# A change to a kernel

A Trainium2 kernel in Tile. Each change is traced through the code before it is run; then its result is given, and at the end why.

## The inputs

From the reference program:

~~~python
kernel_name = 'mk_conv_preact_d2_conv_nhwc192_62bd21'
~~~

The reference program's inputs, by name, type and shape:

~~~text
x: float32 [8, 56, 56, 192]
L0_conv_p_w: float32 [576, 192]
L0_conv_p_b: float32 [576]
L0_conv_q_w: float32 [576, 192]
L0_conv_q_b: float32 [576]
L0_conv_v_w: float32 [576, 192]
L0_conv_v_b: float32 [576]
L0_conv_o_w: float32 [192, 576]
L0_conv_o_b: float32 [192]
L0_conv_slope: float32 [1, 576]
L0_conv_t1_w0: float32 [32, 1]
L0_conv_t1_b0: float32 [32]
L0_conv_t1_ws: float32 [3, 32, 32]
L0_conv_t1_bs: float32 [3, 32]
L0_conv_t1_wo: float32 [576, 32]
L0_conv_t1_bo: float32 [576]
L0_conv_t2_w0: float32 [32, 1]
L0_conv_t2_b0: float32 [32]
L0_conv_t2_ws: float32 [3, 32, 32]
L0_conv_t2_bs: float32 [3, 32]
L0_conv_t2_wo: float32 [576, 32]
L0_conv_t2_bo: float32 [576]
L1_conv_W_in: float32 [768, 192]
L1_conv_conv_w: float32 [384, 1, 3, 3]
L1_conv_conv_b: float32 [384]
L1_conv_x_proj_weight: float32 [8, 44, 384]
L1_conv_dt_projs_weight: float32 [8, 384, 12]
L1_conv_dt_projs_bias: float32 [8, 384]
L1_conv_A_logs: float32 [3072, 16]
L1_conv_Ds: float32 [3072]
L1_conv_ln_w: float32 [384]
L1_conv_ln_b: float32 [384]
L1_conv_W_out: float32 [192, 384]
~~~

## The kernel

This version passes the check below. Parts that the changes do not touch are left out, as marked.

~~~python
from contextlib import ExitStack
import numpy as np
import concourse.bacc as bacc
import concourse.bass as bass
import concourse.tile as tile
from concourse import mybir
from concourse._compat import with_exitstack
from concourse.bass_utils import run_bass_kernel_spmd
from concourse.masks import make_identity
F32 = mybir.dt.float32
AF = mybir.ActivationFunctionType
ALU = mybir.AluOpType
PSUM = bass.MemoryType.PSUM
DRAM = bass.MemoryType.DRAM
IN_TURN = mybir.DependencyInfo(mybir.DependencyClass.Sync, mybir.DependencyReason.DATA)
HW = 56
L = HW * HW
C = 192
CP = 96
NT = 7
T = L // NT
RT = T // HW
D1 = 576
DC = 72
NCH = D1 // DC
LAGS = 2 * HW - 1
RPE = 32
LAMBDA = 0.95
DI = 384
NB = DI // 128
K = 8
N = 16
HN = N // 2
R = 12
XR = 64
W = 127
NG = -(-L // (4 * W))
DIRS = {
# ... lines 39 to 48 left out
def conv_kernel(ctx: ExitStack, tc: tile.TileContext, a: dict, out: bass.AP):
    nc = tc.nc
    B = out.shape[0]
    const = ctx.enter_context(tc.tile_pool(name="const", bufs=1))
    small = ctx.enter_context(tc.tile_pool(name="small", bufs=2))
    dram = ctx.enter_context(tc.tile_pool(name="dram", bufs=1, space=DRAM))
    def load(name, pool=const):
        t = pool.tile(list(a[name].shape), F32, name=name, tag=name)
        nc.sync.dma_start(t, a[name])
        return t
    ident = const.tile([128, 128], F32, name="ident")
    make_identity(nc, ident)
    gmat = load("gmat")
    eps = const.tile([128, 1], F32, name="eps")
    nc.vector.memset(eps, 1e-5)
    gstat = const.tile([CP, B, 2, 2], F32, name="gstat")
    x1d = [dram.tile([CP, 2, L], F32, name=f"x1d{b}") for b in range(B)]
    def group_stats(src, mean, rstd, ps_pool, tag):
        st = small.tile([CP, 2, NT, 6], F32, name="gst")
        mv = small.tile([CP, 2, 2], F32, name="gmv")
# ... lines 69 to 72 left out
        pm = ps_pool.tile([CP, 2], F32, name="pm", tag=tag)
        nc.tensor.matmul(pm, gmat, mv[:, :, 0], start=True, stop=True)
        nc.vector.tensor_copy(mean, pm)
        dv = small.tile([CP, 2], F32, name="gdv")
# ... lines 77 to 79 left out
        pv = ps_pool.tile([CP, 2], F32, name="pv", tag=tag)
        nc.tensor.matmul(pv, gmat, dv, start=True, stop=True)
        sd = small.tile([CP, 2], F32, name="gsd")
        nc.scalar.activation(sd, pv, AF.Sqrt, bias=eps[:CP])
        nc.vector.reciprocal(rstd, sd)
    with ExitStack() as l0:
        w0 = l0.enter_context(tc.tile_pool(name="w0", bufs=1))
        big = l0.enter_context(tc.tile_pool(name="big", bufs=1))
        two = l0.enter_context(tc.tile_pool(name="two", bufs=2))
        ps = l0.enter_context(tc.tile_pool(name="ps", bufs=2, space=PSUM))
        po_pool = l0.enter_context(tc.tile_pool(name="po", bufs=1, space=PSUM))
        wq, wv, wp, wo = (load(n, w0) for n in ("q_wT", "v_wT", "p_wT", "o_wT"))
        qb, vb, pb = (load(n, w0) for n in ("q_b", "v_b", "p_b"))
        ob = load("o_b", w0)
        ad = dram.tile([2, D1, LAGS], F32, name="ad")
        td = dram.tile([2, HW, D1, HW], F32, name="td")
        with tc.tile_pool(name="rpe", bufs=1) as rp:
# ... lines 97 to 100 left out
            zero = rp.tile([DC, HW - 1], F32, name="zero")
            nc.vector.memset(zero, 0.0)
            decay = rp.tile([DC, NCH, LAGS], F32, name="decay")
# ... lines 104 to 114 left out
            for ax, t in enumerate(("t1", "t2")):
                m = {n: load(f"{t}_{n}", rp) for n in ("w0", "b0", "ws", "bs", "wo", "bo")}
                r = rp.tile([RPE, LAGS], F32, name="r0", bufs=2)
                nc.scalar.activation(r, lags, AF.Relu, bias=m["b0"], scale=m["w0"])
                for i in range(3):
                    pr = ps.tile([RPE, LAGS], F32, name="pr", tag="proj")
                    nc.tensor.matmul(pr, m["ws"][:, i, :], r, start=True, stop=True)
                    r = rp.tile([RPE, LAGS], F32, name="r0", bufs=2)
                    nc.scalar.activation(r, pr, AF.Relu, bias=m["bs"][:, i : i + 1])
                am = rp.tile([DC, NCH, LAGS], F32, name="am", bufs=2)
                for ch in range(NCH):
                    pa = ps.tile([DC, LAGS], F32, name="pa", tag="proj")
# ... lines 127 to 136 left out
        lh = [big.tile([120, DC, HW], F32, name=f"lh{i}") for i in range(2)]
        rh = [big.tile([120, DC, HW], F32, name=f"rh{i}") for i in range(2)]
        for t in lh + rh:
            nc.gpsimd.memset(t[32:64], 0.0)
        for b in range(B):
            acc = big.tile([CP, 2, L], F32, name="acc")
            for c in range(2):
                nc.sync.dma_start(acc[:, c, :], a["x"][b, c])
            mean = small.tile([CP, 2], F32, name="mean0")
            rstd = small.tile([CP, 2], F32, name="rstd0")
            group_stats(acc, mean, rstd, ps, "proj")
            xn = big.tile([CP, 2, L], F32, name="xn")
# ... lines 149 to 153 left out
            def project(w, bias, ch, t, name):
                pp = ps.tile([DC, T], F32, name="pp", tag="proj")
# ... lines 156 to 163 left out
                s = two.tile([DC, T], F32, name=name)
                nc.scalar.activation(s, pp, AF.Silu, bias=bias[:, ch : ch + 1])
                return s
            for ch in range(NCH):
# ... lines 168 to 170 left out
                qv = two.tile([DC, L], F32, name="qv")
# ... lines 172 to 175 left out
                for g in range(8):
                    pt = ps.tile([HW, 7, DC], F32, name="pt", tag="turn")
# ... lines 178 to 185 left out
                for g in range(8):
                    pt = ps.tile([HW, 7, DC], F32, name="pt", tag="turn")
# ... lines 188 to 192 left out
                o = big.tile([HW, DC, HW], F32, name="o")
                for g in range(DC // 9):
                    pz = ps.tile([HW, 9, HW], F32, name="pz", tag="toep")
                    for i in range(9):
                        d = g * 9 + i
                        nc.tensor.matmul(pz[:, i, :], lt[:, d, :], rt[:, d, :], start=True, stop=True)
                    if g % 2:
                        nc.vector.tensor_copy(o[:, g * 9 : g * 9 + 9, :], pz)
                    else:
                        nc.scalar.copy(o[:, g * 9 : g * 9 + 9, :], pz)
                for t in range(NT):
                    p = project(wp, pb, ch, t, "p")
                    pt = ps.tile([DC, T], F32, name="pt", tag="turn")
                    for i in range(RT):
                        nc.tensor.transpose(
                            pt[:, i * HW : (i + 1) * HW], o[:, :, t * RT + i], ident[:HW, :HW]
                        )
                    g = two.tile([DC, T], F32, name="g")
                    nc.vector.tensor_mul(g, p, pt)
                    po = po_pool.tile([CP, 2, 512], F32, name="po")
                    for c in range(2):
                        nc.tensor.matmul(
                            po[:, c, :T], wo[:, ch, c * CP : (c + 1) * CP], g, start=True, stop=True
                        )
                    sl_ = slice(t * T, (t + 1) * T)
                    nc.vector.tensor_add(acc[:, :, sl_], acc[:, :, sl_], po[:, :, :T])
            group_stats(acc, gstat[:, b, :, 0], gstat[:, b, :, 1], ps, "proj")
            nc.sync.dma_start(x1d[b], acc)
    w1 = ctx.enter_context(tc.tile_pool(name="w1", bufs=1))
    cw, cb, lnw, lnb, pxb = (load(n, w1) for n in ("conv_w", "conv_b", "ln_w", "ln_b", "px_bias"))
    diag = load("diag", w1)
    an = load("A_logs", w1)
    anf = an.rearrange("p k d n -> p (k d n)")
    nc.scalar.activation(anf, anf, AF.Exp)
    nc.vector.tensor_scalar(anf, anf, -1.0, None, ALU.mult)
    ds = load("Ds", w1)
    dsum = w1.tile([128, NB], F32, name="dsum")
    nc.vector.tensor_reduce(
        dsum, ds.rearrange("p k d -> p d k"), mybir.AxisListType.X, ALU.add
    )
    xod = [[dram.tile([128, NB, L], F32, name=f"xo{b}_{o}") for o in range(3)] for b in range(B)]
    xcd = [dram.tile([128, NB, L], F32, name=f"xc{b}") for b in range(B)]
    ytd = [dram.tile([K, L, DI], F32, name=f"yt{b}") for b in range(B)]
    def halves(t):
        return t.rearrange("p d (h w) -> p d h w", w=HW)
    for b in range(B):
        def normed(pool, t):
            x1 = pool.tile([CP, 2, T], F32, name="x1")
            nc.sync.dma_start(x1, x1d[b][:, :, t * T : (t + 1) * T])
            xn = pool.tile([CP, 2, T], F32, name="x1n")
            for c in range(2):
                nc.vector.tensor_scalar(
                    xn[:, c], x1[:, c], gstat[:, b, c, 0:1], gstat[:, b, c, 1:2], ALU.subtract, ALU.mult
                )
            return x1, xn
        with ExitStack() as st:
            one = st.enter_context(tc.tile_pool(name="prep1", bufs=1))
            pre = st.enter_context(tc.tile_pool(name="prep", bufs=2))
            pm = st.enter_context(tc.tile_pool(name="pp", bufs=4, space=PSUM))
            win = one.tile([CP, 2, 2 * DI], F32, name="win")
            nc.sync.dma_start(win, a["W_inT"])
            xp = [one.tile([128, HW + 2, HW + 2], F32, name=f"xp{d}") for d in range(NB)]
            dg = one.tile([128, NB, 9, 128], F32, name="dg")
            for d in range(NB):
                for edge in (xp[d][:, 0, :], xp[d][:, HW + 1, :], xp[d][:, :, 0], xp[d][:, :, HW + 1]):
                    nc.gpsimd.memset(edge, 0.0)
                for j in range(9):
                    nc.vector.tensor_scalar(
                        dg[:, d, j, :], ident, cw[:, d, j : j + 1], None, ALU.mult
                    )
            for t in range(NT):
                _, xn = normed(pre, t)
                for d in range(NB):
                    pp = pm.tile([128, T], F32, name="pp")
# ... lines 267 to 274 left out
            xc = one.tile([128, NB, L], F32, name="xc")
            xcv = xc.rearrange("p d (h w) -> p d h w", w=HW)
            for t in range(NT):
                for d in range(NB):
                    pc = pm.tile([128, RT, HW], F32, name="pc", tag="pp")
# ... lines 280 to 295 left out
                for o in range(2):
                    xo = pre.tile([128, NB, T], F32, name=f"xo{o}")
                    for par in range(2):
# ... lines 299 to 302 left out
                        if o:
                            nc.gpsimd.tensor_copy(dst, src)
                        else:
                            nc.vector.tensor_copy(dst, src)
                    nc.sync.dma_start(xod[b][o][:, :, t * T : (t + 1) * T], xo)
            xct = xcv.rearrange("p d h w -> p d w h")
            for t in range(NT):
                xo = pre.tile([128, NB, T], F32, name="xo2", tag="xo0")
                for par in range(2):
                    src = xct[:, :, t * RT + par : (t + 1) * RT : 2, :]
                    dst = halves(xo)[:, :, par::2, :]
                    if par:
                        nc.gpsimd.tensor_copy(dst, src[:, :, :, ::-1])
                    else:
                        nc.vector.tensor_copy(dst, src)
                nc.sync.dma_start(xod[b][2][:, :, t * T : (t + 1) * T], xo)
        with ExitStack() as st:
            one = st.enter_context(tc.tile_pool(name="scan1", bufs=1))
            pre = st.enter_context(tc.tile_pool(name="front", bufs=2))
            blk = st.enter_context(tc.tile_pool(name="blk", bufs=5))
            hp = st.enter_context(tc.tile_pool(name="hp", bufs=4))
            cbp = st.enter_context(tc.tile_pool(name="cbp", bufs=3))
            cdp = st.enter_context(tc.tile_pool(name="cdp", bufs=3, space=DRAM))
            pb = st.enter_context(tc.tile_pool(name="pb", bufs=3, space=PSUM))
            pmisc = st.enter_context(tc.tile_pool(name="pmisc", bufs=1, space=PSUM))
            pyp = st.enter_context(tc.tile_pool(name="pyp", bufs=1, space=PSUM))
            das = [one.tile([128, 2, HN, W + 1], F32, name=f"da{i}") for i in range(4)]
            for t in das:
                nc.gpsimd.memset(t[:, :, :, 0], 0.0)
            yps = pyp.tile([W, 2, 2, 128], F32, name="yps")
            st.enter_context(tc.manual_schedule())
            weights = {}
            class Group:
                def __init__(self, k, g):
                    self.k, self.g = k, g
                    self.place, self.o, self.rev = DIRS[k]
                    self.nch = 4 if g < L // (4 * W) else 1
                    self.n = self.nch * W
                    u0 = g * 4 * W
                    self.m = min(self.n, L - u0)
                    self.p0 = L - u0 - self.m if self.rev else u0
                    self.ns = (self.nch + 1) // 2
                    self.ncs = self.nch // self.ns
                    self.w2 = self.ncs * W
                    self.cb, self.dut, self.bd = [], [], []
                    self.tag = "" if self.nch > 1 else "_last"
                def load(self):
                    if self.g == 0:
                        xpw = pre.tile([128, NB, XR], F32, name="xpw")
                        nc.sync.dma_start(xpw, a["x_proj"][:, :, self.k, :])
                        dtw = pre.tile([R + 1, DI], F32, name="dtw")
                        nc.sync.dma_start(dtw, a["dt_w"][:, self.k, :])
                        weights[self.k] = xpw, dtw
                    n, m = self.n, self.m
                    self.xs = pre.tile([128, NB, n], F32, name="xs", tag="xs" + self.tag)
                    lo = n - m if self.rev else 0
                    if m < n:
                        z = slice(0, n - m) if self.rev else slice(m, n)
                        nc.gpsimd.memset(self.xs[:, :, z], 0.0)
                    nc.sync.dma_start(
                        self.xs[:, :, lo : lo + m], xod[b][self.o][:, :, self.p0 : self.p0 + m]
                    )
                def project(self, d):
                    if d == 0:
                        self.px = pmisc.tile([XR, 512], F32, name="px", tag="misc")
                    nc.tensor.matmul(
                        self.px[:, : self.n],
                        weights[self.k][0][:, d],
                        self.xs[:, d],
                        start=(d == 0),
                        stop=(d == NB - 1),
                    )
                def projected(self):
                    self.pxs = pre.tile([XR, self.n], F32, name="pxs", tag="pxs" + self.tag)
                    src = self.px[:, : self.n]
                    if self.rev:
                        src = src[:, ::-1]
                    nc.scalar.activation(self.pxs, src, AF.Identity, bias=pxb)
                def to_dram(self):
                    self.cd = cdp.tile([2, N, 2 * W], F32, name="cd")
                    for s in range(self.ns):
                        nc.sync.dma_start(
                            self.cd[s, :, : self.w2], self.pxs[48 : 48 + N, s * self.w2 : (s + 1) * self.w2]
                        )
                def broadcast(self, s):
                    cbt = cbp.tile([128, N, 2 * W], F32, name="cbt")
                    nc.sync.dma_start(
                        cbt[:, :, : self.w2],
                        self.cd[s : s + 1, :, : self.w2].to_broadcast([128, N, self.w2]),
                    )
                    self.cb.append(cbt)
                def steps(self, d):
                    if d == 0:
                        self.delta = pre.tile([128, NB, self.n], F32, name="delta", tag="delta" + self.tag)
                    self.pd = pmisc.tile([128, 512], F32, name="pd", tag="misc")
                    nc.tensor.matmul(
                        self.pd[:, : self.n],
                        weights[self.k][1][:, d * 128 : (d + 1) * 128],
                        self.pxs[0 : R + 1],
                        start=True,
                        stop=True,
                    )
                def stepped(self, d):
                    nc.scalar.copy(self.delta[:, d], self.pd[:, : self.n])
                def softplus(self):
                    v = self.delta.rearrange("p d l -> p (d l)")
                    nc.scalar.activation(v, v, AF.Softplus)
                def all_steps(self):
                    self.delta = pre.tile([128, NB, self.n], F32, name="delta", tag="delta" + self.tag)
                    self.pd = pmisc.tile([128, 512], F32, name="pd", tag="misc")
                    for d in range(NB):
                        nc.tensor.matmul(
                            self.pd[:, d * self.n : (d + 1) * self.n],
                            weights[self.k][1][:, d * 128 : (d + 1) * 128],
                            self.pxs[0 : R + 1],
                            start=True,
                            stop=True,
                        )
                def all_stepped(self):
                    nc.scalar.activation(
                        self.delta.rearrange("p d l -> p (d l)"), self.pd[:, : NB * self.n], AF.Softplus
                    )
                def product(self, c):
                    part = slice(c * W, (c + 1) * W)
                    xs = self.xs[:, :, ::-1] if self.rev else self.xs
                    self.du = pre.tile([128, NB, W], F32, name="du")
                    nc.gpsimd.tensor_mul(self.du, self.delta[:, :, part], xs[:, :, part])
                def turn(self, c):
                    self.pt = pmisc.tile([W, 512], F32, name="pt", tag="misc")
                    for d in range(NB):
                        nc.tensor.transpose(self.pt[:, d * 128 : (d + 1) * 128], self.du[:, d], ident)
                    nc.tensor.transpose(
                        self.pt[:, DI : DI + XR], self.pxs[:, c * W : (c + 1) * W], ident[:XR, :XR]
                    )
                def turned(self, c):
                    dut = blk.tile([W, DI], F32, name="dut")
                    nc.scalar.copy(dut, self.pt[:, :DI])
                    self.dut.append(dut)
                def diagonal(self, c):
                    bd = blk.tile([W, N, 64], F32, name="bd")
                    nc.vector.tensor_tensor(
                        bd,
                        diag[:W].rearrange("p (o j) -> p o j", o=1).to_broadcast([W, N, 64]),
                        self.pt[:, DI + 32 : DI + 32 + N]
                        .rearrange("p (n o) -> p n o", o=1)
                        .to_broadcast([W, N, 64]),
                        ALU.mult,
                    )
                    self.bd.append(bd)
                def plan(self, at):
                    f = self.first
                    if self.nch == 1:
                        for d in range(NB):
                            at("PE", f - 23, self.project, d)
                        at("ACT", f - 22, self.projected)
                        at("SP", f - 22, self.to_dram)
                        at("PE", f - 21, self.all_steps)
                        at("ACT", f - 20, self.all_stepped)
                        start = f - 19
                    else:
                        for d in range(NB):
                            at("PE", f - 22 + d, self.project, d)
                            at("PE", f - 18 + 2 * d, self.steps, d)
                            at("ACT", f - 17 + 2 * d, self.stepped, d)
                        at("ACT", f - 19, self.projected)
                        at("SP", f - 19, self.to_dram)
                        at("ACT", f - 12, self.softplus)
                        start = f - 10
                    for c in range(self.nch):
                        at("POOL", start + 2 * c - 1, self.product, c)
                        at("PE", start + 2 * c, self.turn, c)
                        at("ACT", start + 2 * c + 1, self.turned, c)
                        at("DVE", start + 2 * c + 2, self.diagonal, c)
            def states(half):
                return slice(half * HN, half * HN + HN)
            class Pair:
                def __init__(self, G, s, d, i):
                    self.G, self.s, self.d, self.i = G, s, d, i
                    self.ended = [None, None]
                def exps(self, half):
                    G = self.G
                    da = das[2 * (self.i % 2) + half]
                    src = G.delta[:, self.d, self.s * 2 * W : self.s * 2 * W + G.w2]
                    for n in range(HN):
                        col = half * HN + n
                        yield nc.scalar.activation(
                            da[:, : G.ncs, n, 1:],
                            src.rearrange("p (c t) -> p c t", t=W),
                            AF.Exp,
                            scale=an[:, G.k, self.d, col : col + 1],
                        )
                def summed(self):
                    G = self.G
                    if self.d == 0:
                        G.yt = pre.tile([W, 2, DI], F32, name="yt")
                    nc.scalar.copy(
                        G.yt[:, : G.ncs, self.d * 128 : (self.d + 1) * 128], yps[:, self.i % 2, : G.ncs]
                    )
                def store(self):
                    G = self.G
                    for c in range(G.ncs):
                        u = (self.s * 2 + c) * W
                        r = min(W, G.m - u)
                        first = G.g * 4 * W + u
                        nc.sync.dma_start(ytd[b][G.place, first : first + r, :], G.yt[:r, c])
            class Unit:
                def __init__(self, P, c, half):
                    self.P, self.c, self.half = P, c, half
                def products(self, r):
                    P = self.P
                    dut, bd = P.G.dut[2 * P.s + self.c], P.G.bd[2 * P.s + self.c]
                    nr = min(64, W - 64 * r)
                    for q in range(2):
                        n0 = self.half * HN + 4 * q
                        part = slice(64 * r, 64 * r + nr)
                        mm = nc.tensor.matmul(
                            self.bx[:, 4 * q : 4 * q + 4, 1 + 64 * r : 1 + 64 * r + nr],
                            dut[part, P.d * 128 : (P.d + 1) * 128],
                            bd[part, n0 : n0 + 4, :nr],
                            start=True,
                            stop=True,
                        )
                        if r:
                            tc.add_manual_dep(mm.ins, self.slot, IN_TURN, reason="bank")
                        else:
                            self.last = mm.ins.name
                def low(self):
                    self.bx = pb.tile([128, HN, W + 1], F32, name="bx")
                    self.products(0)
                def before(self):
                    P = self.P
                    if self.c:
                        prev = P.ended[self.half][:, :, W]
                    else:
                        prev = P.carry[:, P.d, states(self.half)]
                    slot = nc.scalar.copy(self.bx[:, :, 0], prev)
                    tc.add_manual_dep(slot.ins, self.last, IN_TURN, reason="bank")
                    self.slot = slot.ins.name
                def high(self):
                    self.products(1)
                def scan(self):
                    P = self.P
                    self.h = hp.tile([128, HN, W + 1], F32, name="h")
                    nc.vector.tensor_tensor_scan(
                        self.h.rearrange("p n t -> p (n t)"),
                        das[2 * (P.i % 2) + self.half][:, self.c].rearrange("p n t -> p (n t)"),
                        self.bx.rearrange("p n t -> p (n t)"),
                        0.0,
                        ALU.mult,
                        ALU.add,
                    )
                    P.ended[self.half] = self.h
                def keep(self):
                    P = self.P
                    nc.scalar.copy(P.carry[:, P.d, states(self.half)], self.h[:, :, W])
                def times_c(self):
                    P, G = self.P, self.P.G
                    self.hc = hp.tile([128, HN, W], F32, name="hc")
                    nc.gpsimd.tensor_tensor(
                        self.hc,
                        self.h[:, :, 1:],
                        G.cb[P.s][:, states(self.half), self.c * W : (self.c + 1) * W],
                        ALU.mult,
                    )
                def sums(self):
                    for n in range(HN):
                        nc.tensor.matmul(
                            yps[:, self.P.i % 2, self.c],
                            lhsT=self.hc[:, n],
                            rhs=ident,
                            start=(self.half == 0 and self.c == 0 and n == 0),
                            stop=(self.half == 1 and n == HN - 1),
                            is_transpose=True,
                            skip_group_check=True,
                        )
            groups = [Group(k, g) for k in DIRS for g in range(NG)]
            pairs, units, cb_uses = [], [], []
            for G in groups:
                G.first = len(units)
                for s in range(G.ns):
                    for d in range(NB):
                        P = Pair(G, s, d, len(pairs))
                        P.first = len(units)
                        pairs.append(P)
                        units += [Unit(P, c, half) for c in range(G.ncs) for half in range(2)]
                    cb_uses.append((G, s, len(units)))
            plan = {}
            def at(engine, step, call, *args):
                plan.setdefault((engine, step), []).append((call, args))
            def do(engine, step):
                calls = plan.pop((engine, step), [])
                for call, args in calls:
                    call(*args)
                return len(calls)
            for i, G in enumerate(groups):
                G.plan(at)
                at("SP", max(G.first - 34, -25), G.load)
            for i, (G, s, _) in enumerate(cb_uses):
                free = cb_uses[i - 3][2] + 2 if i >= 3 else -99
                at("SP", max(G.first + 12 * s - 15, free), G.broadcast, s)
            for step in range(-25, -2):
                for engine in ("DVE", "PE", "ACT", "SP", "POOL"):
                    do(engine, step)
            exps = [(P, half, e) for P in pairs for half in range(2) for e in [P.exps(half)]]
            left = HN
            credit = 0.0
            def may_exp(t):
                if not exps:
                    return False
                P, half, _ = exps[0]
                if P.i >= 2:
                    Q = pairs[P.i - 2]
                    if t <= Q.first + 2 * Q.G.ncs - 2 + half:
                        return False
                return True
            def must_exp(t):
                if not exps:
                    return False
                P, half, _ = exps[0]
                return t >= P.first + half - 1
            def one_exp():
                nonlocal left
                next(exps[0][2])
                left -= 1
                if left == 0:
                    exps.pop(0)
                    left = HN
            def unit(t):
                return units[t] if 0 <= t < len(units) else None
            carry = None
            store = None
            for t in range(-2, len(units) + 6):
                credit = min(credit, 0.0) + 2.4
                if (U := unit(t + 1)) is not None:
                    if U.P.G.g == 0 and t + 1 == U.P.G.first:
                        carry = one.tile([128, NB, N], F32, name="carry", bufs=2)
                        nc.gpsimd.memset(carry, 0.0)
                    U.P.carry = carry
                if (U := unit(t + 2)) is not None:
                    U.low()
                if (U := unit(t + 1)) is not None:
                    U.before()
                    U.high()
                    credit -= 0.1
                if (U := unit(t - 1)) is not None and U.c == U.P.G.ncs - 1 and U.P.G.g < NG - 1:
                    U.keep()
                    credit -= 0.1
                if store is not None:
                    store.store()
                    store = None
                if (U := unit(t - 4)) is not None and U.half and U.c == U.P.G.ncs - 1:
                    U.P.summed()
                    credit -= 0.35
                    if U.P.d == NB - 1:
                        store = U.P
                if (U := unit(t - 3)) is not None:
                    U.sums()
                n = do("ACT", t)
                credit -= 0.5 * n
                while must_exp(t):
                    one_exp()
                    credit -= 0.4
                do("DVE", t)
                if (U := unit(t)) is not None:
                    U.scan()
                do("PE", t)
                if (U := unit(t - 1)) is not None:
                    U.times_c()
                do("POOL", t)
                do("SP", t)
                while credit > 0.2 and may_exp(t):
                    one_exp()
                    credit -= 0.4
            assert not (plan or exps or store)
        with ExitStack() as st:
            one = st.enter_context(tc.tile_pool(name="ln1", bufs=1))
            wk = st.enter_context(tc.tile_pool(name="ln", bufs=2))
            pm = st.enter_context(tc.tile_pool(name="lnp", bufs=2, space=PSUM))
            py = st.enter_context(tc.tile_pool(name="lny", bufs=2, space=PSUM))
            win = one.tile([CP, 2, 2 * DI], F32, name="win")
            nc.sync.dma_start(win, a["W_inT"])
            wout = one.tile([128, NB, C], F32, name="wout")
            nc.sync.dma_start(wout, a["W_outT"])
            ones = one.tile([128, 128], F32, name="ones")
            nc.vector.memset(ones, 1.0 / DI)
            for t in range(NT):
                pos = slice(t * T, (t + 1) * T)
                x1, xn = normed(wk, t)
                xc = wk.tile([128, NB, T], F32, name="xc")
                nc.sync.dma_start(xc, xcd[b][:, :, pos])
                ysum = py.tile([128, NB, 512], F32, name="ysum", tag="py")
                yv = ysum[:, :, :T].rearrange("p d (h w) -> p d h w", w=HW)
                for h0 in (0, 1, 4, 5):
                    yk = wk.tile([2 * HW, K, DI], F32, name="yk", bufs=3)
                    h = t * RT + h0
                    for place, o, rev in DIRS.values():
                        if o == 2:
                            continue
                        eng = nc.scalar if rev else nc.sync
                        for i in range(2):
                            at = (HW - 3 - h if rev else h) + 2 * i
                            eng.dma_start(
                                yk[i * HW : (i + 1) * HW, place], ytd[b][place, at * HW : (at + 1) * HW]
                            )
                    for rev in range(2):
# ... lines 708 to 738 left out
                y = wk.tile([128, NB, T], F32, name="y")
# ... lines 740 to 743 left out
                p1 = pm.tile([128, T], F32, name="p1", tag="pm")
                for d in range(NB):
                    nc.tensor.matmul(p1, ones, y[:, d], start=(d == 0), stop=(d == NB - 1))
                yc = wk.tile([128, NB, T], F32, name="yc")
                for d in range(NB):
                    nc.vector.tensor_sub(yc[:, d], y[:, d], p1)
                sq = wk.tile([128, NB, T], F32, name="sq")
                nc.scalar.activation(sq, yc, AF.Square)
                p2 = pm.tile([128, T], F32, name="p2", tag="pm")
                for d in range(NB):
                    nc.tensor.matmul(p2, ones, sq[:, d], start=(d == 0), stop=(d == NB - 1))
                rs = wk.tile([128, T], F32, name="rs")
                nc.scalar.activation(rs, p2, AF.Sqrt, bias=eps)
                nc.vector.reciprocal(rs, rs)
                pz = py.tile([128, NB, 512], F32, name="pz", tag="py")
# ... lines 759 to 767 left out
                sz = wk.tile([128, NB, T], F32, name="sz", tag="sq")
# ... lines 769 to 775 left out
                po = py.tile([128, NB, 512], F32, name="po", tag="py")
# ... lines 777 to 787 left out
def _laid_out(i):
    def t(v):
        return np.ascontiguousarray(np.asarray(v, np.float32))
    def split(v, p):
        v = np.asarray(v, np.float32)
        return t(np.swapaxes(v.reshape(-1, p, *v.shape[1:]), 0, 1))
    a = {}
    x = np.asarray(i["x"], np.float32)
    a["x"] = t(x.reshape(x.shape[0], L, 2, CP).transpose(0, 2, 3, 1))
    for n in "qvp":
        a[f"{n}_wT"] = split(np.asarray(i[f"L0_conv_{n}_w"]).T, CP)
        a[f"{n}_b"] = split(i[f"L0_conv_{n}_b"], DC)
    a["o_wT"] = split(np.asarray(i["L0_conv_o_w"]).T, DC)
    a["o_b"] = split(i["L0_conv_o_b"], CP)
    a["slope"] = split(np.asarray(i["L0_conv_slope"])[0], DC)
    for n in ("t1", "t2"):
        p = f"L0_conv_{n}_"
        a[f"{n}_w0"] = t(i[p + "w0"])
        a[f"{n}_b0"] = t(np.asarray(i[p + "b0"])[:, None])
        a[f"{n}_ws"] = t(np.asarray(i[p + "ws"]).transpose(2, 0, 1))
        a[f"{n}_bs"] = t(np.asarray(i[p + "bs"]).T)
        a[f"{n}_wo"] = t(np.asarray(i[p + "wo"]).T)
        a[f"{n}_bo"] = split(i[p + "bo"], DC)
    p = "L1_conv_"
    a["W_inT"] = split(np.asarray(i[p + "W_in"]).T, CP)
    a["conv_w"] = split(np.asarray(i[p + "conv_w"]).reshape(DI, 9), 128)
    for n in ("conv_b", "ln_w", "ln_b"):
        a[n] = split(i[p + n], 128)
    xw = np.asarray(i[p + "x_proj_weight"], np.float32)
    padded = np.zeros((K, XR, DI), np.float32)
    padded[:, :R] = xw[:, :R]
    padded[:, 32 : 32 + N] = xw[:, R : R + N]
    padded[:, 48 : 48 + N] = xw[:, R + N :]
    a["x_proj"] = t(padded.reshape(K, XR, NB, 128).transpose(3, 2, 0, 1))
    a["px_bias"] = t((np.arange(XR) == R)[:, None])
    a["diag"] = t(np.arange(128)[:, None] % 64 == np.arange(64))
    dw = np.asarray(i[p + "dt_projs_weight"], np.float32).transpose(2, 0, 1)
    a["dt_w"] = t(np.concatenate([dw, np.asarray(i[p + "dt_projs_bias"], np.float32)[None]], 0))
    a["A_logs"] = t(np.asarray(i[p + "A_logs"]).reshape(K, NB, 128, N).transpose(2, 0, 1, 3))
    a["Ds"] = t(np.asarray(i[p + "Ds"]).reshape(K, NB, 128).transpose(2, 0, 1))
    a["W_outT"] = split(np.asarray(i[p + "W_out"]).T, 128)
    a["gmat"] = np.kron(np.eye(CP // 6), np.full((6, 6), 1 / 6)).astype(np.float32)
    lag = np.arange(1 - HW, HW, dtype=np.float32)
    a["lags"] = t(np.broadcast_to(np.where(lag < 0, -HW - lag, lag), (RPE, LAGS)))
    return a
def kernel(**inputs):
    arrays = _laid_out(inputs)
    nc = bacc.Bacc("TRN2", target_bir_lowering=False, num_devices=1)
    aps = {
        n: nc.dram_tensor(f"in_{n}", v.shape, F32, kind="ExternalInput").ap() for n, v in arrays.items()
    }
    B = arrays["x"].shape[0]
    out = nc.dram_tensor("out_y", (B, 2, CP, L), F32, kind="ExternalOutput").ap()
    with tile.TileContext(nc) as tc:
        conv_kernel(tc, aps, out)
    r = run_bass_kernel_spmd(nc, [{f"in_{n}": v for n, v in arrays.items()}], core_ids=[0])
    y = np.asarray(r.results[0]["out_y"])
    return np.ascontiguousarray(y.transpose(0, 3, 1, 2)).reshape(B, HW, HW, C)
~~~

## The check

Each version is built for the chip and then run in the instruction-level simulator with its race detector on. The run must end, and the outputs must be finite and agree with the reference within bounds. A version can fail by a data race, a semaphore race, a deadlock, NaN or inf, wrong values, a read of memory that it has not written, or a refusal by the build. The simulator fills memory that was never written with NaN and refuses most reads of bytes that still belong to an earlier tile. Tile gives a tile its slot at its first write; tiles of one tag take their slots in the order in which the code first writes them, while other ready work may be reordered; a deadlock over slots is found when the kernel is built. The race detector takes semaphore waits and drains, with what follows from them, as order. Queue order serves between TensorE's matmuls and transposes, except in the row-tile case below; on another engine it does not order a compute instruction's write after an earlier compute instruction's read, whatever the distance. It also counts as data races, when nothing orders them, two engines on one PSUM bank and 32-partition quadrant, reads included; two matmuls from different row tiles of one tiling mode into one bank and quadrant; and two Pool instructions in which different Q7 cores both read or both write the same 16 partitions, the cores being counted from each operand's start partition. A wait on an engine's compute instruction covers its earlier compute instructions. Most reads of SBUF or PSUM bytes last written under another tensor's name are refused, padding included.

## Change 1, to the kernel above

~~~diff
--- before.py
+++ after.py
@@ -220,7 +220,6 @@
             nc.sync.dma_start(x1d[b], acc)
     w1 = ctx.enter_context(tc.tile_pool(name="w1", bufs=1))
     cw, cb, lnw, lnb, pxb = (load(n, w1) for n in ("conv_w", "conv_b", "ln_w", "ln_b", "px_bias"))
-    diag = load("diag", w1)
     an = load("A_logs", w1)
     anf = an.rearrange("p k d n -> p (k d n)")
     nc.scalar.activation(anf, anf, AF.Exp)
@@ -233,6 +232,12 @@
     xod = [[dram.tile([128, NB, L], F32, name=f"xo{b}_{o}") for o in range(3)] for b in range(B)]
     xcd = [dram.tile([128, NB, L], F32, name=f"xc{b}") for b in range(B)]
     ytd = [dram.tile([K, L, DI], F32, name=f"yt{b}") for b in range(B)]
+    bdd = [dram.tile([2, 64 * 64 * N], F32, name=f"bd{i}") for i in range(4)]
+    with tc.tile_pool(name="none", bufs=1) as p:
+        none = p.tile([128, 64 * N], F32, name="none")
+        nc.vector.memset(none, 0.0)
+        for t in bdd:
+            nc.sync.dma_start(t.rearrange("h (s x) -> (h s) x", s=64), none)
     def halves(t):
         return t.rearrange("p d (h w) -> p d h w", w=HW)
     for b in range(B):
@@ -333,8 +338,8 @@
             st.enter_context(tc.manual_schedule())
             weights = {}
             class Group:
-                def __init__(self, k, g):
-                    self.k, self.g = k, g
+                def __init__(self, k, g, i):
+                    self.k, self.g, self.i = k, g, i
                     self.place, self.o, self.rev = DIRS[k]
                     self.nch = 4 if g < L // (4 * W) else 1
                     self.n = self.nch * W
@@ -435,18 +440,22 @@
                         self.pt[:, DI : DI + XR], self.pxs[:, c * W : (c + 1) * W], ident[:XR, :XR]
                     )
                 def turned(self, c):
-                    dut = blk.tile([W, DI], F32, name="dut")
-                    nc.scalar.copy(dut, self.pt[:, :DI])
+                    dut = blk.tile([W, DI + XR], F32, name="dut")
+                    nc.scalar.copy(dut, self.pt[:, : DI + XR])
                     self.dut.append(dut)
-                def diagonal(self, c):
-                    bd = blk.tile([W, N, 64], F32, name="bd")
-                    nc.vector.tensor_tensor(
-                        bd,
-                        diag[:W].rearrange("p (o j) -> p o j", o=1).to_broadcast([W, N, 64]),
-                        self.pt[:, DI + 32 : DI + 32 + N]
-                        .rearrange("p (n o) -> p n o", o=1)
-                        .to_broadcast([W, N, 64]),
-                        ALU.mult,
+                def diagonal_out(self, c):
+                    image = bdd[(self.i + c) % 4]
+                    for h in range(2):
+                        rows = slice(64 * h, min(64 * h + 64, W))
+                        nr = rows.stop - rows.start
+                        to = image[h].rearrange("(o x) -> o x", o=1)
+                        to = bass.AP(to.tensor, to.offset, [[65 * N, nr], [1, N]])
+                        nc.sync.dma_start(to, self.dut[c][rows, DI + 32 : DI + 32 + N])
+                def diagonal_in(self, c):
+                    bd = blk.tile([128, 64, N], F32, name="bd")
+                    nc.sync.dma_start(
+                        bd.rearrange("p j n -> p (j n)"),
+                        bdd[(self.i + c) % 4].rearrange("h (s x) -> (h s) x", s=64),
                     )
                     self.bd.append(bd)
                 def plan(self, at):
@@ -472,7 +481,8 @@
                         at("POOL", start + 2 * c - 1, self.product, c)
                         at("PE", start + 2 * c, self.turn, c)
                         at("ACT", start + 2 * c + 1, self.turned, c)
-                        at("DVE", start + 2 * c + 2, self.diagonal, c)
+                        at("SP", start + 2 * c + 1, self.diagonal_out, c)
+                        at("SP", start + 2 * c + 3, self.diagonal_in, c)
             def states(half):
                 return slice(half * HN, half * HN + HN)
             class Pair:
@@ -508,38 +518,36 @@
             class Unit:
                 def __init__(self, P, c, half):
                     self.P, self.c, self.half = P, c, half
-                def products(self, r):
+                def products(self, turn):
                     P = self.P
                     dut, bd = P.G.dut[2 * P.s + self.c], P.G.bd[2 * P.s + self.c]
-                    nr = min(64, W - 64 * r)
-                    for q in range(2):
+                    if turn == 0:
+                        self.bx = pb.tile([128, HN, W + 1], F32, name="bx")
+                    for r in range(2):
+                        q = (r + turn) % 2
                         n0 = self.half * HN + 4 * q
-                        part = slice(64 * r, 64 * r + nr)
+                        nr = min(64, W - 64 * r)
+                        rows = slice(64 * r, 64 * r + nr)
                         mm = nc.tensor.matmul(
                             self.bx[:, 4 * q : 4 * q + 4, 1 + 64 * r : 1 + 64 * r + nr],
-                            dut[part, P.d * 128 : (P.d + 1) * 128],
-                            bd[part, n0 : n0 + 4, :nr],
+                            dut[rows, P.d * 128 : (P.d + 1) * 128],
+                            bd[rows, :nr, n0 : n0 + 4].rearrange("p j n -> p n j"),
                             start=True,
                             stop=True,
                         )
-                        if r:
-                            tc.add_manual_dep(mm.ins, self.slot, IN_TURN, reason="bank")
-                        else:
-                            self.last = mm.ins.name
-                def low(self):
-                    self.bx = pb.tile([128, HN, W + 1], F32, name="bx")
-                    self.products(0)
+                        if turn:
+                            tc.add_manual_dep(mm.ins, self.between, IN_TURN, reason="bank")
+                    self.last = mm.ins.name
+                def turns_part(self, other):
+                    tc.add_manual_dep(other.ins, self.last, IN_TURN, reason="bank")
+                    self.between = other.ins.name
                 def before(self):
                     P = self.P
                     if self.c:
                         prev = P.ended[self.half][:, :, W]
                     else:
                         prev = P.carry[:, P.d, states(self.half)]
-                    slot = nc.scalar.copy(self.bx[:, :, 0], prev)
-                    tc.add_manual_dep(slot.ins, self.last, IN_TURN, reason="bank")
-                    self.slot = slot.ins.name
-                def high(self):
-                    self.products(1)
+                    return nc.scalar.copy(self.bx[:, :, 0], prev)
                 def scan(self):
                     P = self.P
                     self.h = hp.tile([128, HN, W + 1], F32, name="h")
@@ -575,7 +583,10 @@
                             is_transpose=True,
                             skip_group_check=True,
                         )
-            groups = [Group(k, g) for k in DIRS for g in range(NG)]
+            groups = []
+            for k in DIRS:
+                for g in range(NG):
+                    groups.append(Group(k, g, sum(G.nch for G in groups)))
             pairs, units, cb_uses = [], [], []
             for G in groups:
                 G.first = len(units)
@@ -590,10 +601,11 @@
             def at(engine, step, call, *args):
                 plan.setdefault((engine, step), []).append((call, args))
             def do(engine, step):
-                calls = plan.pop((engine, step), [])
-                for call, args in calls:
+                cost = 0.0
+                for call, args in plan.pop((engine, step), []):
                     call(*args)
-                return len(calls)
+                    cost += 3.5 if call.__name__ in ("softplus", "all_stepped") else 0.5
+                return cost
             for i, G in enumerate(groups):
                 G.plan(at)
                 at("SP", max(G.first - 34, -25), G.load)
@@ -605,6 +617,7 @@
                     do(engine, step)
             exps = [(P, half, e) for P in pairs for half in range(2) for e in [P.exps(half)]]
             left = HN
+            last = None
             credit = 0.0
             def may_exp(t):
                 if not exps:
@@ -621,8 +634,8 @@
                 P, half, _ = exps[0]
                 return t >= P.first + half - 1
             def one_exp():
-                nonlocal left
-                next(exps[0][2])
+                nonlocal left, last
+                last = next(exps[0][2])
                 left -= 1
                 if left == 0:
                     exps.pop(0)
@@ -638,11 +651,13 @@
                         carry = one.tile([128, NB, N], F32, name="carry", bufs=2)
                         nc.gpsimd.memset(carry, 0.0)
                     U.P.carry = carry
+                if (U := unit(t + 1)) is not None:
+                    U.products(1)
                 if (U := unit(t + 2)) is not None:
-                    U.low()
+                    U.products(0)
+                last = None
                 if (U := unit(t + 1)) is not None:
-                    U.before()
-                    U.high()
+                    last = U.before()
                     credit -= 0.1
                 if (U := unit(t - 1)) is not None and U.c == U.P.G.ncs - 1 and U.P.G.g < NG - 1:
                     U.keep()
@@ -657,8 +672,7 @@
                         store = U.P
                 if (U := unit(t - 3)) is not None:
                     U.sums()
-                n = do("ACT", t)
-                credit -= 0.5 * n
+                credit -= do("ACT", t)
                 while must_exp(t):
                     one_exp()
                     credit -= 0.4
@@ -673,6 +687,10 @@
                 while credit > 0.2 and may_exp(t):
                     one_exp()
                     credit -= 0.4
+                if (U := unit(t + 2)) is not None:
+                    if last is None:
+                        last = nc.scalar.copy(eps, eps)
+                    U.turns_part(last)
             assert not (plan or exps or store)
         with ExitStack() as st:
             one = st.enter_context(tc.tile_pool(name="ln1", bufs=1))
@@ -820,7 +838,6 @@
     padded[:, 48 : 48 + N] = xw[:, R + N :]
     a["x_proj"] = t(padded.reshape(K, XR, NB, 128).transpose(3, 2, 0, 1))
     a["px_bias"] = t((np.arange(XR) == R)[:, None])
-    a["diag"] = t(np.arange(128)[:, None] % 64 == np.arange(64))
     dw = np.asarray(i[p + "dt_projs_weight"], np.float32).transpose(2, 0, 1)
     a["dt_w"] = t(np.concatenate([dw, np.asarray(i[p + "dt_projs_bias"], np.float32)[None]], 0))
     a["A_logs"] = t(np.asarray(i[p + "A_logs"]).reshape(K, NB, 128, N).transpose(2, 0, 1, 3))
~~~

### Trace

1. The diff, in order.
 - `diag` is dropped from `w1`, and its host array goes too.
 - Four DRAM tiles `bdd` [2, 65536] are added, zeroed from SBUF tile `none` [128, 1024].
 - `Group` gains `i`, a running chunk count.
 - `turned` copies 448 columns of `pt` into a wider `dut`.
 - `diagonal` (DVE) becomes `diagonal_out` and `diagonal_in`, both DMAs on SP. `bd` is now [128, 64, N].
 - `plan` places them at `start+2c+1` and `start+2c+3`.
 - `products(turn)` pairs row tile r with bank q = (r+turn)%2. Manual edges go through `self.between`.
 - `before` loses its own edges.
 - `do` returns a cost, and `one_exp` records `last`.
 - The main loop issues turn 1 of unit t+1, then turn 0 of unit t+2, and calls `turns_part(last)` at the step's end.

2. Zeroing. `t.rearrange("h (s x) -> (h s) x", s=64)` has h stride 65536 = 64*1024, so the dims merge to [128, 1024], the shape of `none`. The memset writes `none` before the DMA. The source tile dies with its pool, whose release depends on its accessors. All bytes of each image therefore get written under the image's own name.

3. Diagonal addresses. Element (h, s, j, n) is at h*65536 + s*1024 + j*16 + n. With j = s that is s*1040 + n, and `65 * N` = 1040. Last trip for h=0: 63*1040+15 = 65535, the last element of the half. For h=1, nr = 127-64 = 63, so row s=63 stays zero. Source `self.dut[c][rows, DI + 32 : DI + 32 + N]` is columns 416:432, the B columns formerly read from `pt`. No destination element is named twice, and the last dim is contiguous.

4. Is all of `pt[:, : DI + XR]` written? Three transposes fill 0:384, and the `pxs` transpose fills 384:448 from 64 rows, all produced by `projected`. Yes.

5. Values. `bd[w, j, n]` holds B[w, n] where j = w%64, otherwise zero. `bd[rows, :nr, n0 : n0 + 4].rearrange("p j n -> p n j")` gives [64, 4, 64] for r=0 and [63, 4, 63] for r=1, matching output columns 1..64 and 65..127. Turn 0 does (r0,q0),(r1,q1); turn 1 does (r0,q1),(r1,q0). All four blocks are covered once. `start=True` clears only bits, and nothing accumulates, so the earlier block's data survives.

6. Image reuse: can chunk n+4 overwrite an image before chunk n is loaded? Indices advance by 4 per full group and 1 for the last: 0, 4, ..., 24, then 25 for the next k. Full group at f: outs f-9, f-7, f-5, f-3; ins f-7, f-5, f-3, f-1. The next out on the same image is many steps later in issue order. With the final group at F, G5's chunk 3 is loaded at F-25, the final chunk goes out at F-18 and in at F-16, and the next k's chunk 0 goes out at F-3. DMAs on one queue are not ordered by it, as the Trainium skill's DMA page says. Here Tile tracks RAW and WAR on the DRAM tile, and the hand-built AP keeps `to.tensor` and `to.offset`, so the waits are Tile's.

7. Slots of `dut` and `bd` (5 each). Full group at f: chunk 2's last unit is f+21, turn 1 at step f+20; chunk 3's is f+23, at f+22. The next group's `turned` falls at f+15, 17, 19, 21. At f+21 the live ones are chunk 3 and the new four: five. The last `bd` comes at f+23, after those releases. Final group: at F-18, G5's four plus one is five; at F+3, the final chunk plus four is five. Every release precedes the claim in issue order. First use also fits: chunk 1's `bd` is issued at f-5, and unit f+2's turn 0 at step f; chunk 3 at f-1, needed for unit f+14 at f+12.

8. Row tiles: is turn 1 of r=0 in bank 1 ordered after turn 0 of r=1 there? Step t issues turn 0 of unit t+2, sets `last = None`, then `before` or an exp sets `last`. `turns_part` makes that ACT instruction wait on `self.last`, the r=1 matmul, which covers r=0. At step t+1 both turn-1 matmuls get an edge to `self.between`. PE, ACT, PE forms a semaphore chain. Within a turn the row tiles use different banks (4 heads * 128 * 4 = 2 KiB each). At t=-2, where `before` is absent, an exp or `nc.scalar.copy(eps, eps)` serves.

9. Slot reuse across units: unit t+2 takes unit t-1's `bx`. Its matmuls wait for the scan of t-1, itself behind both turns. Closed for row tiles too. PSUM: `pb` 6 banks, `pmisc` 1, `yps` 1, eight in all.

10. `before` without its explicit edge: its copy into `self.bx[:, :, 0]` touches both banks right after turn 1, at disjoint bytes. When `last` ends as an exp, no manual edge reaches this copy. Tile's bank tracker serialises two engines on one bank within a tensor, so the copy waits for turn 1. When `last` is the copy, its edge to a later matmul covers this as well. The scan reads after both.

11. Cycle check: every new edge points to something issued earlier. The step-t exp waits for turn 0 of t+2, which waits for the scan of t-1, whose exps came in earlier steps through `must_exp`. Less credit delays only optional exps; `must_exp` ignores credit. `plan` entries end at f-1, so the assertion holds. Removing the DVE reader of `pt` leaves ACT's copy as its reader before the single misc slot turns over.

12. Space: `dut` adds 5*256 = 1280 B, `diag` frees 256, and `bd` stays at 4096 B per slot. The scan pools come to 32768+384+49536+29440+32640+48768 = 193536 B; the outer pools add about 4 KB, near 197.5 KB against about 212,800 B. It fits.

13. Weighing: no certain fault found. The riskiest access is the `before` copy beside turn-1 matmuls in the same banks, closed by the bank tracking; next come the cross-row-tile writes, closed by `tc.add_manual_dep(mm.ins, self.between, IN_TURN, reason="bank")` with `turns_part`. The DRAM images rest on Tile following the hand-built AP. The forecast is a pass.

Verdict before the run: it passes the check (chance of passing: 81 in 100).

### Result

The version passed the check. It also gave the right result on a Trainium2 chip.

## Why change 1 passed

A near version failed with a data race:

~~~text
PsumBankConflict: PSUM bank conflict (core 0): PE WRITE(bx_30606) and the earlier PE WRITE(bx_30606) both use PSUM bank 1, partitions 0-31, and nothing orders them: the earlier instruction is PE instruction #19253 and engine PE is only synchronized with PE instructions through #19251. PSUM collision: two Tensor Engine matmuls from different row tiles (stationary operands at SBUF partitions 64 and 0, tiling mode 64x128) write the same PSUM bank quadrant (partitions 0-127 and 0-127) without ordering. The PE array runs different row tiles of one tiling mode concurrently; on trn2 this is NRT error 1004 (PSUM_COLLISION) at 4 or more fp32 columns per matmul and silently wrong sums at 1-2 columns.
[cut]
~~~

From that version to this one (the hunks that bear on the fault; 7 others are left out):

~~~diff
--- before.py
+++ after.py
@@ -13,4 +13,5 @@
 PSUM = bass.MemoryType.PSUM
 DRAM = bass.MemoryType.DRAM
+IN_TURN = mybir.DependencyInfo(mybir.DependencyClass.Sync, mybir.DependencyReason.DATA)
 HW = 56
 L = HW * HW
@@ -518,11 +529,17 @@
                         nr = min(64, W - 64 * r)
                         rows = slice(64 * r, 64 * r + nr)
-                        nc.tensor.matmul(
+                        mm = nc.tensor.matmul(
                             self.bx[:, 4 * q : 4 * q + 4, 1 + 64 * r : 1 + 64 * r + nr],
                             dut[rows, P.d * 128 : (P.d + 1) * 128],
-                            bd[rows, n0 : n0 + 4, :nr],
+                            bd[rows, :nr, n0 : n0 + 4].rearrange("p j n -> p n j"),
                             start=True,
                             stop=True,
                         )
+                        if turn:
+                            tc.add_manual_dep(mm.ins, self.between, IN_TURN, reason="bank")
+                    self.last = mm.ins.name
+                def turns_part(self, other):
+                    tc.add_manual_dep(other.ins, self.last, IN_TURN, reason="bank")
+                    self.between = other.ins.name
                 def before(self):
                     P = self.P
@@ -531,5 +548,5 @@
                     else:
                         prev = P.carry[:, P.d, states(self.half)]
-                    nc.scalar.copy(self.bx[:, :, 0], prev)
+                    return nc.scalar.copy(self.bx[:, :, 0], prev)
                 def scan(self):
                     P = self.P
@@ -598,4 +618,5 @@
             exps = [(P, half, e) for P in pairs for half in range(2) for e in [P.exps(half)]]
             left = HN
+            last = None
             credit = 0.0
             def may_exp(t):
@@ -614,6 +635,6 @@
                 return t >= P.first + half - 1
             def one_exp():
-                nonlocal left
-                next(exps[0][2])
+                nonlocal left, last
+                last = next(exps[0][2])
                 left -= 1
                 if left == 0:
@@ -635,9 +656,7 @@
                 if (U := unit(t + 2)) is not None:
                     U.products(0)
-                    if t < 3:
-                        drain = pmisc.tile([128, 128], F32, name="drain", tag="misc")
-                        nc.tensor.transpose(drain, ident, ident)
+                last = None
                 if (U := unit(t + 1)) is not None:
-                    U.before()
+                    last = U.before()
                     credit -= 0.1
                 if (U := unit(t - 1)) is not None and U.c == U.P.G.ncs - 1 and U.P.G.g < NG - 1:
@@ -669,4 +688,8 @@
                     one_exp()
                     credit -= 0.4
+                if (U := unit(t + 2)) is not None:
+                    if last is None:
+                        last = nc.scalar.copy(eps, eps)
+                    U.turns_part(last)
             assert not (plan or exps or store)
         with ExitStack() as st:
~~~

The easiest break is between turns of one `bx`: turn 0 writes each bank from one row tile, turn 1 from the other. The rule, in the message and the Trainium skill's PSUM page, is that different row tiles of one tiling mode writing one bank and quadrant need an order, and TensorE queue order gives none.

Here `turns_part(last)` makes an ScalarE instruction, `before`'s copy, an exp or `nc.scalar.copy(eps, eps)`, wait for `self.last`. That is the turn's r=1 matmul, and the wait covers r=0. Both turn-1 matmuls then wait for `self.between` through `tc.add_manual_dep(mm.ins, self.between, IN_TURN, reason="bank")`. The path PE, ACT, PE uses semaphores. Within one turn the row tiles use different banks.

The near version issued the same turns with no such edges. Its only aid was a `drain` transpose for `t < 3`, itself a TensorE instruction, and otherwise whatever waits happened to fall between. The message shows the gap: two writes to `bx_30606` in bank 1, stationary operands at partitions 64 and 0, the earlier being #19253 while waits covered only through #19251. Likely these are a turn-0 and a turn-1 matmul.

The kernel before the change ordered them by `before`'s copy, with `self.last` and `self.slot`.

The trace in hindsight. The forecast was right. Step 8 decided it: it followed the wait from turn 0 through the ScalarE instruction to turn 1, including t=-2, where `before` is absent. Step 9 closed the reuse of a `bx` slot through the scan.

Step 13 ranked the `before` copy above the row-tile pair. The near run failed on the row-tile pair.

The pass settles the doubts of steps 6 and 10, which leaned on Tile: that it follows the hand-built AP on the `bdd` images, and that it orders `before`'s copy after turn 1 without a manual edge. It also settles the slot counts of step 7 and the space of step 12. No step rested on a left-out line.

To carry over. When matmuls from two row tiles of one tiling mode write one PSUM bank and quadrant in successive turns, look for a wait or an explicit drain between the turns, such as the semaphore path through another engine here, on every step, the first included; for the race detector, extra TensorE matmuls or transposes between them do not by themselves order them.
